# A change to a kernel

A Trainium2 kernel in raw Bass. Each change is traced through the code before it is run; then its result is given, and at the end why.

## The inputs

From the reference program:

~~~python
kernel_name = 'mk_adj_preln_d2_adj_r2_9b021c'
_drawn_inputs = setup_inputs
def setup_inputs(seed: int=0):
    np.random.seed(seed)
    _w = jnp.asarray
    def _rec_inputs():
        import jax
        import jax.numpy as jnp
        _gk = jax.random.key(seed)
        x = -0.0005207 + 1.001 * jax.random.normal(jax.random.fold_in(_gk, 1), (8192, 128), jnp.float32)
        _a = jax.random.bernoulli(jax.random.fold_in(_gk, 2), 0.00195312, (8192, 8192))
        _a = jnp.logical_or(_a, jnp.swapaxes(_a, -1, -2))
        _a = jnp.logical_or(_a, jnp.eye(8192, dtype=bool))
        adj = _a.astype(jnp.int32)
        return (x, adj)
    x, adj = _rec_inputs()
    def _L0_gnn_setup():
        import jax, jax.numpy as jnp
        import numpy as np
        N = 4096
        F_IN = 128
        F_OUT = 128
        ALPHA = 0.2
        NEG_BIG = -9000000000000000.0
        key = jax.random.key(seed)
        k1, k2, k3, k4 = jax.random.split(key, 4)
        h = jax.random.normal(k1, (N, F_IN), dtype=jnp.float32)
        adj = jax.random.randint(k2, (N, N), 0, 2, dtype=jnp.int32)
        W = jax.random.normal(k3, (F_IN, F_OUT), dtype=jnp.float32) * (1.414 / np.sqrt(F_IN))
        a = jax.random.normal(k4, (2 * F_OUT, 1), dtype=jnp.float32) * (1.414 / np.sqrt(2 * F_OUT))
        return {'h': h, 'adj': adj, 'W': W, 'a': a}
    _L0_gnn_all = _L0_gnn_setup()
    _L0_gnn_in = {k: v for k, v in _L0_gnn_all.items() if k in ('W', 'a')}
    del _L0_gnn_all
    def _L1_gnn_setup():
        import jax, jax.numpy as jnp
        import numpy as np
        N, D, H = (4096, 128, 128)
        KEEP_RATIO = 0.5
        TEMP = 1.0
        COS_EPS = 0.0001
        NEG = -9000000000000000.0
        def _cos_normalize(x):
            n = jnp.linalg.norm(x, axis=-1, keepdims=True)
            return x / jnp.maximum(n, COS_EPS)
        key = jax.random.key(seed)
        k1, k2, k3, k4 = jax.random.split(key, 4)
        features = jax.random.normal(k1, (N, D), dtype=jnp.float32)
        adj = jax.random.randint(k2, (N, N), 0, 2, dtype=jnp.int32)
        Wq = jax.random.normal(k3, (H, D), dtype=jnp.float32) * 0.001
        Wk = jax.random.normal(k4, (H, D), dtype=jnp.float32) * 0.001
        return {'features': features, 'adj': adj, 'Wq': Wq, 'Wk': Wk}
    _L1_gnn_all = _L1_gnn_setup()
    _L1_gnn_in = {k: v for k, v in _L1_gnn_all.items() if k in ('Wq', 'Wk')}
    del _L1_gnn_all
    return {'x': x, 'adj': adj, 'L0_gnn_W': _L0_gnn_in['W'], 'L0_gnn_a': _L0_gnn_in['a'], 'L1_gnn_Wq': _L1_gnn_in['Wq'], 'L1_gnn_Wk': _L1_gnn_in['Wk']}
def setup_inputs(seed=0):
    import zlib
    import numpy as np
    out = dict(_drawn_inputs(seed))
    spreads = {}
    factors = {}
    for name, (base, spread) in spreads.items():
        noise = np.random.default_rng([zlib.crc32(name.encode()), seed]).standard_normal(out[name].shape)
        drawn = base * np.exp(spread * noise) if base else spread * noise
        out[name] = jnp.asarray(drawn.astype(out[name].dtype))
    for name, factor in factors.items():
        out[name] = (out[name] * factor).astype(out[name].dtype)
    return out
~~~

## The kernel

This version passes the check below. Parts that the changes do not touch are left out, as marked.

~~~python
import numpy as np
import concourse.bass as bass
from concourse import mybir
from contextlib import ExitStack
F32, F16, I32 = mybir.dt.float32, mybir.dt.float16, mybir.dt.int32
ALU = mybir.AluOpType
ACT = mybir.ActivationFunctionType
AX = mybir.AxisListType
N, D, P = 8192, 128, 128
T = N // P
IW = 512
NI = N // IW
# ... lines 13 to 18 left out
NC0 = N // C0
# ... lines 20 to 32 left out
LIFT_V = 4.0
BELOW = 1.0 - 2.0 ** -11
EMPTY = 2.0 ** -110
COS_EPS = 1e-4
ZT = 4
ZR = 4
# ... lines 39 to 48 stand in the diff
EPI1 = ("some", "max", "recip", "scale", "keep", "kept", "lows", "y")
def graph_layers(nc, x, adj, w, wt, a, wqk, wkq, out):
    ctx = ExitStack()
    with ctx:
        def sb(name, shape, dt=F32):
            return ctx.enter_context(nc.sbuf_tensor(name, shape, dt))
        def sem(name):
            return ctx.enter_context(nc.semaphore(name))
# ... lines 57 to 62 left out
        w_scale = sb("w_scale", [P, 6])
# ... lines 64 to 69 left out
        small = sb("small", [P, 5, T])
# ... lines 71 to 88 left out
        adj_ring = ring[:, 0:RING, :].bitcast(I32)
# ... lines 90 to 104 left out
        k_row_sb = scratch[0:FOLDS[1], 14 * IW:14 * IW + P]
# ... lines 106 to 110 left out
        norms = ab_col
        q_scale = th_col
        k_scale = f_col
# ... lines 114 to 123 left out
        bank = ctx.enter_context(nc.psum_tensor("bank", [P, 8, 512], F32))
# ... lines 125 to 160 left out
        s_x1w = sem("x1_written")
# ... lines 162 to 165 left out
        s_wtop = sem("weight_tops_ready")
        s_wk = sem("weight_split_step")
        s_ht = sem("ht_ready")
        s_hc = sem("ht_copied")
        s_qk = sem("qk_ready")
# ... lines 171 to 176 stand in the diff
        s_rw = sem("key_factor_rows_written")
        s_rk = sem("key_factors_in")
        s_kt = sem("keys_ready")
        s_ks = sem("keys_scaled")
        s_hi = sem("keys_high")
# ... lines 182 to 194 left out
        def acc0(par, it):
            b, k = 3 * par + it // 3, it % 3
            return bank[:, b, k * (D + 1):(k + 1) * (D + 1)]
        def acc0_group(par, b):
            n = min(3, IT0 - 3 * b)
            return bank[:, 3 * par + b, 0:n * (D + 1)].rearrange("p (n c) -> p n c", n=n)
        def ht_bank(g):
            return bank[:, 6 + g % 2, :].bitcast(F16)
        def qk_pair(g):
            return 0 if g < EARLY else 2 * ((g - EARLY) % 2) if g < LATE else 6
        def qk_banks(g):
            b = qk_pair(g)
            return bank[:, b:b + 2, :].rearrange("p b n -> p (b n)")
        def squares(g):
            return sq_ring[:, g % 2, :] if g < LATE else r_ring[:, 0, :]
        def key_bank(i):
            return bank[:, 4 if i == 0 else 6 if i == 1 else 4 + 2 * ((i - 1) % 2), :]
        def both(g):
            return q_buf[:, :, bass.ds(g * IW, IW)]
        def acc1(par, it):
            return bank[:, 4 + 2 * par + it // 2, (it % 2) * UW:(it % 2) * UW + D + 1]
        def acc1_wide(par, it):
            return bank[:, 4 + 2 * par + it // 2, 0:UW]
# ... lines 218 to 222 left out
            return slot(k, F16).rearrange("p (b j n s) -> p b j n s", b=2, j=2, s=2)[:, :, :, :, 1 - part]
        def chunks0(chunk):
            for c in range(NC0):
                chunk(c, c % 2)
        def chunks1(chunk):
# ... lines 228 to 234 stand in the diff
                q = slice(X_GROUPS[i] * IW, X_GROUPS[i + 1] * IW)
                sp.dma_start(xs[:, q], x[:, q]).then_inc(s_x[i], 16)
            load_x(0)
            load_x(1)
            sp.dma_start(w_ext[:, 0:D], w).then_inc(s_w, 16)
# ... lines 240 to 246 left out
            def load0(c, j, k):
                sp.dma_start(slot(k, I32).rearrange("p (b j n) -> p b j n", b=2, j=1),
# ... lines 249 to 262 left out
            def chunk(c, par):
                first = isinstance(c, int) and c == 0
                last = isinstance(c, int) and c == NC0 - 1
# ... lines 266 to 269 left out
                if not first:
                    group(0)
                if not (first or last):
# ... lines 273 to 276 left out
                if first:
# ... lines 278 to 280 left out
            for k in range(RING):
                sp.wait_ge(s_used, NC0 * U0 - RING0 + k + 1)
                load1(0, k, k)
            sp.wait_ge(s_rr, 1)
            sp.dma_start(k_rows[0:FOLDS[1], :], k_row_sb).then_inc(s_rw, 16)
            sp.wait_ge(s_rw, 16)
            sp.wait_ge(s_p, NC0 * U0)
            sp.dma_start(e_t, k_rows.rearrange("t p -> (t p)")[0:IW].rearrange("(o n) -> o n", o=1)
                         .to_broadcast([P, IW])).then_inc(s_rk, 16)
            def chunk1(i, par):
                first = isinstance(i, int) and i == 0
# ... lines 292 to 295 left out
                if not first:
                    group(0)
                if first:
                    for g in range(1, G1):
                        group(g)
                    sp.wait_ge(s_rr, 2)
                    sp.dma_start(k_rows[FOLDS[1]:T, :], k_rows_sb[FOLDS[1]:T, :]).then_inc(s_rw, 16)
# ... lines 303 to 307 left out
        def _(pool):
# ... lines 309 to 314 left out
            for g in range(TG):
# ... lines 316 to 319 left out
                nc.gpsimd.tensor_scalar(h_ring[:, g % 2, 3 * P:4 * P], xs[:, t * P:(t + 1) * P],
                                        rstd[:, t:t + 1], nbias[:, t:t + 1], ALU.mult, ALU.add).then_inc(s_h1p, 1)
            pool.wait_ge(s_ab, 5)
            nc.gpsimd.partition_all_reduce(ab_top[:, :], ab_max[:, :], P, bass.bass_isa.ReduceOp.max).then_inc(s_top, 1)
            nc.gpsimd.tensor_copy(ident16[:, :], ident[:, :]).then_inc(s_ident, 1)
# ... lines 325 to 337 stand in the diff
            nc.scalar.activation(w_ext[:, D:VW], bank[:, 7, 0:2], ACT.Copy).then_inc(s_wa_sb, 1)
            def copy_h1t(g, start=False):
                act.wait_ge(s_h1t, g + 1)
                if not start:
                    act.wait_ge(s_wh, g - 1)
                nc.scalar.activation(ht_ring[:, g % 2, :], bank[:, g % 2, :], ACT.Relu,
                                     accum_out=h_sums[:, g:g + 1]).then_inc(s_h1c, 1)
            def evac1(g):
                act.wait_ge(s_wh, g + 1)
                for b in range(2):
                    src = bank[:, 2 + 2 * (g % 2) + b, 0:2 * VW].rearrange("p (n c) -> p n c", n=2)
                    ins = nc.scalar.activation(v0[:, 4 * g + 2 * b:4 * g + 2 * b + 2, :], src, ACT.Copy)
                ins.then_inc(s_whc, 1)
            def root1(q):
                act.wait_ge(s_stat, len(LN) * q + LN.index("var") + 1)
                nc.scalar.activation(small[:, 4, 16 * q:16 * q + 16], small[:, 3, 16 * q:16 * q + 16],
# ... lines 354 to 366 left out
            def mask0(c, u):
# ... lines 368 to 370 left out
                nc.scalar.activation(slot(k), slot(k, I32), ACT.Sign).then_inc(s_sg, 1)
            mask0(0, 0)
            act.wait_ge(s_vsum, 1)
            nc.scalar.activation(v_sum[:, 0:D], bank[:, 6, 0:D], ACT.Copy).then_inc(s_vsum, 1)
            act.wait_ge(s_at, 1)
            act.wait_ge(s_ab, 13)
            nc.scalar.activation(at_sb, bank[0:T, 7, 0:P], ACT.Exp, bias=shift[0:T, 1:2]).then_inc(s_atc, 1)
# ... lines 378 to 384 left out
            def sizes():
                act.wait_ge(s_w, 64)
                nc.scalar.activation(w_tmp[:, 0:2 * D], wqk_sb[:, :], ACT.Abs, accum_out=w_scale[:, 0:1]).then_inc(s_wsum, 1)
                act.wait_ge(s_m0, 1)
                nc.scalar.activation(m_sb[:, :], bank[:, 7, 0:D], ACT.Copy).then_inc(s_wk, 1)
                nc.scalar.activation(w_tmp[:, 2 * D:3 * D], bank[:, 7, 0:D], ACT.Abs, accum_out=w_scale[:, 1:2]).then_inc(s_wsum, 1)
# ... lines 391 to 396 left out
            def epilogue(c, par):
                at = lambda step: len(EPI0) * c + EPI0.index(step) + 1
                def quotient():
# ... lines 400 to 404 left out
                    if not (isinstance(c, int) and c == NC0 - 1):
# ... lines 406 to 411 left out
                def root():
                    act.wait_ge(s_ev, at("x1"))
                    act.dma_start(x1_dram[:, bass.ds(c * C0, C0)], xs[:, bass.ds(c * C0, C0)]).then_inc(s_x1w, 16)
                    act.wait_ge(s_ev, at("var"))
                    nc.scalar.activation(small[:, 4, 0:IT0], small[:, 3, 0:IT0], ACT.Sqrt,
# ... lines 417 to 432 left out
            def chunk(c, par):
                first = isinstance(c, int) and c == 0
                if first:
                    parts = {2 * (q - ZR) + 2: (lambda q=q: value_high(q)) for q in range(ZR, T // ZT)}
                    parts[25] = lambda: preset(1)
# ... lines 438 to 442 left out
                else:
                    parts = dict(zip((5, 9, 13, 17), epilogue(c - 1, 1 - par)))
                    if c == 1:
                        parts[24] = sizes
                for u in range(2 if first else 0, U0):
                    mask0(c, u)
                    if u in parts:
                        parts[u]()
            chunks0(chunk)
            act.wait_ge(s_x1w, 16 * (NC0 - 1))
            def square(g):
                act.wait_ge(s_qk, g + 1)
                if g > LATE:
                    act.wait_ge(s_red, g)
                elif 2 <= g < LATE:
                    act.wait_ge(s_hs, g - 1)
                nc.scalar.activation(squares(g), qk_banks(g), ACT.Square).then_inc(s_sq, 1)
            def key_high(i):
                act.wait_ge(s_ks, i + 1)
                nc.scalar.activation(k_buf[:, 0, i * IW:(i + 1) * IW], e_t, ACT.Copy).then_inc(s_hi, 1)
            def load_factors(i):
                act.wait_ge(s_lo, i)
                act.wait_ge(s_rw, 16 if i * IT1 < FOLDS[1] else 32)
                row = k_rows.rearrange("t p -> (t p)")[i * IW:(i + 1) * IW].rearrange("(o n) -> o n", o=1)
                act.dma_start(e_t, row.to_broadcast([P, IW])).then_inc(s_rk, 16)
            quotient, exponential, ln_root, normalised = epilogue(NC0 - 1, 1)
            for g in range(EARLY):
# ... lines 470 to 487 stand in the diff
                for hf in halves:
                    act.wait_ge(s_s, 2 * n + hf + 1)
                    for m in range(2):
                        j = 4 * (n % (T // 4)) + 2 * hf + m
                        ins = nc.scalar.activation(p_ring[:, k, (2 * hf + m) * IW:(2 * hf + m + 1) * IW],
                                                   bank[:, 2 * hf + m, :], ACT.Exp, scale=q_scale[:, j:j + 1])
# ... lines 494 to 508 left out
                    act.dma_start(out[:, bass.ds(i * IW, IW)], e_y).then_inc(s_out, 16)
                return quotient, store
            def residual(i):
                if i == 0:
                    act.wait_ge(s_red, NI)
                act.dma_start(e_x1, x1_dram[:, bass.ds(i * IW, IW)]).then_inc(s_fin, 16)
# ... lines 515 to 521 stand in the diff
                             (2, 3): lambda: load_factors(i + 2)}
                    if i + 1 >= NI:
                        parts.pop((0, 2))
# ... lines 525 to 532 stand in the diff
                        n = RING * (G1 * i + g) + k
# ... lines 534 to 539 stand in the diff
                            parts[g, k]()
            chunks1(chunk1)
            high_part(NI * RING * G1 - 1, RING - 1)
            for part in epilogue1(NI - 1, 1):
                part()
            act.wait_ge(s_out, 16 * NI)
        @block.vector
        def _(dve):
            V = nc.vector
            def variance(stats, lo, hi, at, done):
                me, mo = stats[:, lo:hi, 1], stats[:, lo:hi, 4]
                qe, qo = stats[:, lo:hi, 2], stats[:, lo:hi, 5]
                diff, total, sq, var = (small[:, i, lo:hi] for i in range(4))
                V.tensor_tensor(diff, me, mo, ALU.subtract).then_inc(done, 1)
                V.tensor_tensor(total, me, mo, ALU.add).then_inc(done, 1)
                V.tensor_tensor(sq, qe, qo, ALU.add).then_inc(done, 1)
                dve.wait_ge(done, at("m2"))
                V.tensor_tensor(var, diff, diff, ALU.mult).then_inc(done, 1)
                dve.wait_ge(done, at("dsq"))
                V.tensor_scalar(var, var, 0.25, EPS, ALU.mult, ALU.add).then_inc(done, 1)
                dve.wait_ge(done, at("between"))
                V.scalar_tensor_tensor(var, sq, 1.0 / D, var, ALU.mult, ALU.add).then_inc(done, 1)
            def scale_bias(lo, hi, at, done):
                V.reciprocal(rstd[:, lo:hi], small[:, 4, lo:hi]).then_inc(done, 1)
                dve.wait_ge(done, at("rstd"))
                V.scalar_tensor_tensor(nbias[:, lo:hi], small[:, 1, lo:hi], -0.5, rstd[:, lo:hi],
                                       ALU.mult, ALU.mult).then_inc(done, 1)
            def norm1(g):
                if g >= 2:
                    dve.wait_ge(s_h1t, g - 1)
                for k in range(3):
                    t = 4 * g + k
                    ins = V.tensor_scalar(h_ring[:, g % 2, k * P:(k + 1) * P], xs[:, t * P:(t + 1) * P],
                                          rstd[:, t:t + 1], nbias[:, t:t + 1], ALU.mult, ALU.add)
# ... lines 574 to 609 left out
            V.tensor_scalar(ab_col[:, 0, :], v0[:, :, D], 1.0 - ALPHA, None, ALU.mult).then_inc(s_ab, 1)
            V.tensor_scalar(ab_col[:, 1, :], v0[:, :, D + 1], ALPHA - 1.0, None, ALU.mult).then_inc(s_ab, 1)
# ... lines 612 to 624 left out
            V.scalar_tensor_tensor(shift[:, 2:3], top_b, ALPHA - 1.0, top_a, ALU.mult, ALU.subtract).then_inc(s_ab, 1)
            dve.wait_ge(s_ab, 9)
            V.tensor_scalar(shift[:, 1:2], shift[:, 0:1], -1.0, LIFT, ALU.mult, ALU.add).then_inc(s_ab, 1)
            dve.wait_ge(s_ab, 11)
            V.tensor_tensor(f_col[:, :], f_col[:, :], v0[:, :, D + 1], ALU.add).then_inc(s_ab, 1)
            dve.wait_ge(s_ab, 12)
            V.scalar_tensor_tensor(shift[:, 3:4], shift[:, 2:3], 0.0, top_b, ALU.max, ALU.add).then_inc(s_ab, 1)
            dve.wait_ge(s_ab, 15)
            V.tensor_scalar(shift[:, 4:5], shift[:, 3:4], -1.0, LIFT_V, ALU.mult, ALU.add).then_inc(s_ab, 1)
            def split_words(word, x, done, first):
                halves = word.bitcast(F16).rearrange("p (n s) -> p n s", s=2)
                V.tensor_scalar(halves[:, :, 1], x, BELOW, None, ALU.mult).then_inc(done, 1)
                dve.wait_ge(done, first)
                V.tensor_tensor(halves[:, :, 0], x, halves[:, :, 1], ALU.subtract).then_inc(done, 1)
# ... lines 639 to 644 left out
            def value_scaled(q):
# ... lines 646 to 648 left out
                V.tensor_tensor(vz_ring[:, q % ZR, :, :], v0[:, ZT * q:ZT * q + ZT, 0:D + 1], f4,
                                ALU.mult).then_inc(s_vz, 1)
# ... lines 651 to 655 left out
            def epilogue(c, par):
# ... lines 657 to 663 left out
                def negative():
                    dve.wait_ge(s_free, c + 1)
                    V.tensor_scalar(e_buf, z_buf, 0.0, None, ALU.min).then_inc(s_ev, 1)
                def residual():
                    dve.wait_ge(s_ea, 3 * c + 1)
                    V.scalar_tensor_tensor(z_buf, z_buf, 0.0, e_buf, ALU.max, ALU.add).then_inc(s_ev, 1)
                    dve.wait_ge(s_ev, at("elu"))
                    x1 = xs[:, bass.ds(c * C0, C0)]
                    V.scalar_tensor_tensor(x1, z_buf, -1.0, x1, ALU.add, ALU.add).then_inc(s_ev, 1)
# ... lines 673 to 680 left out
                def scales():
                    dve.wait_ge(s_ea, 3 * c + 2)
                    scale_bias(0, IT0, at, s_ev)
                def split():
                    dve.wait_ge(s_ea, 3 * c + 3)
                    h8 = h_buf.rearrange("p (t f) -> p t f", f=D)
                    hi = u_buf[:, bass.ds(c * IT0, IT0), 0:D]
                    V.tensor_copy(hi, h8).then_inc(s_ev, 1)
# ... lines 689 to 694 stand in the diff
                V.tensor_scalar(tops, tops, TINY, 1.0 / W_TOP, ALU.max, ALU.mult).then_inc(s_wk, 1)
                dve.wait_ge(s_wk, 2)
                V.reciprocal(scales, tops).then_inc(s_wk, 1)
                dve.wait_ge(s_wk, 3)
                for src, tmp, col in ((wqk_sb, 0, 4), (m_sb, 2 * D, 5)):
                    n = src.shape[1]
                    V.tensor_scalar(w_tmp16[:, 2 * tmp:2 * tmp + n], src[:, :], w_scale[:, col:col + 1], None,
                                    ALU.mult).then_inc(s_wk, 1)
                dve.wait_ge(s_wk, 5)
                for src, tmp, col in ((wqk_sb, 0, 4), (m_sb, 2 * D, 5)):
                    n = src.shape[1]
                    V.scalar_tensor_tensor(w_tmp16[:, 2 * tmp + n:2 * tmp + 2 * n], src[:, :], w_scale[:, col:col + 1],
                                           w_tmp16[:, 2 * tmp:2 * tmp + n], ALU.mult, ALU.subtract).then_inc(s_wk, 1)
                V.tensor_tensor(w_scale[:, 1:2], w_scale[:, 4:5], w_scale[:, 4:5], ALU.mult).then_inc(s_wk, 1)
                dve.wait_ge(s_wk, 8)
                V.tensor_scalar(w_scale[:, 0:1], w_scale[:, 1:2], (LIFT_H * COS_EPS) ** 2, None, ALU.mult).then_inc(s_wk, 1)
# ... lines 711 to 713 left out
                V.tensor_tensor(w_scale[:, 1:2], w_scale[:, 1:2], w_scale[:, 3:4], ALU.mult).then_inc(s_wk, 1)
            def chunk(c, par):
                first = isinstance(c, int) and c == 0
                if first:
                    parts = {2 * (q - ZR) + 1: (lambda q=q: value_scaled(q)) for q in range(ZR, T // ZT)}
                    parts |= {2 * (q - ZR) + 2: (lambda q=q: value_low(q)) for q in range(ZR, T // ZT)}
# ... lines 720 to 724 left out
                else:
                    parts = dict(zip((3, 7, 10, 11, 15, 19), epilogue(c - 1, 1 - par)))
                    if c == 1:
                        parts[27] = split_weights
                dve.wait_ge(s_rin[par], 8 * c + 16 - 8 * par)
                dve.nop(nofuse=True)
                for u in range(U0):
# ... lines 732 to 734 left out
                    dve.nop(nofuse=True)
                    for jj in range(2):
                        half = words0(k)[:, :, jj, :]
                        ins = V.scalar_tensor_tensor(half, r_ring[:, par, :].rearrange("p (b n) -> p b n", b=2),
                                                     th_word[:, 2 * u + jj:2 * u + jj + 1], half, ALU.max, ALU.mult)
# ... lines 740 to 752 stand in the diff
                    src = half_ring[:, g % 2, :]
                else:
                    dve.wait_ge(s_sq, g + 1)
# ... lines 756 to 791 stand in the diff
                dve.wait_ge(s_kt, i + 1)
                dve.wait_ge(s_rk, 16 * (i + 1))
                V.tensor_tensor(e_t, key_bank(i), e_t, ALU.mult).then_inc(s_ks, 1)
            def key_low(i):
                dve.wait_ge(s_hi, i + 1)
# ... lines 797 to 838 stand in the diff
                V.scalar_tensor_tensor(p_ring[:, k, :], adj_ring[:, k, :], 0.0, p_ring[:, k, :],
                                       ALU.is_gt, ALU.mult).then_inc(s_m, 1)
            def low_part(n, k):
                dve.wait_ge(s_ph, n + 1)
                V.tensor_tensor(hl_buf[:, 1, k, :], p_ring[:, k, :], hl_buf[:, 0, k, :],
                                ALU.subtract).then_inc(s_pl, 1)
            def epilogue1(i, par):
                at = lambda step: len(EPI1) * i + EPI1.index(step) + 1
                s = bank[:, 4 + 2 * par:6 + 2 * par, D:D + UW + 1:UW]
                c4 = lambda row: den[:, row, 0:IT1]
                c22 = lambda row: c4(row).rearrange("p (b n) -> p b n", b=2)
                def factors():
                    dve.wait_ge(s_pv, RING * G1 * (i + 1))
                    V.tensor_scalar(c22(1), s, 0.0, 0.5 / LIFT_H, ALU.is_gt, ALU.mult).then_inc(s_fv, 1)
                    V.tensor_scalar(c22(0), s, TINY, None, ALU.max).then_inc(s_fv, 1)
                    dve.wait_ge(s_fv, at("max"))
                    V.reciprocal(c4(2), c4(0)).then_inc(s_fv, 1)
                    dve.wait_ge(s_fv, at("recip"))
                    V.tensor_tensor(c4(3), c4(2), c4(1), ALU.mult).then_inc(s_fv, 1)
                    V.tensor_scalar(c4(0), c4(1), -1.0, 1.0 / LIFT_H, ALU.mult, ALU.add).then_inc(s_fv, 1)
                def kept():
# ... lines 860 to 865 left out
                    for it in range(IT1):
                        f = slice(it * P, (it + 1) * P)
                        ins = V.scalar_tensor_tensor(e_y[:, f], e_h[:, f], den[:, 0, it:it + 1], e_x1[:, f],
                                                     ALU.mult, ALU.add)
                    ins.then_inc(s_fv, 1)
                def total():
                    dve.wait_ge(s_fv, at("kept"))
                    dve.wait_ge(s_ofree, i + 1)
                    for it in range(0, IT1, 2):
                        f = slice(it * P, (it + 1) * P)
                        ins = V.scalar_tensor_tensor(e_y[:, f], acc1_wide(par, it)[:, D + 2:UW], den[:, 3, it:it + 1],
                                                     e_y[:, f], ALU.mult, ALU.add)
                    ins.then_inc(s_fv, 1)
                    dve.wait_ge(s_fv, at("lows"))
                    V.tensor_tensor(e_y, e_y, e_t, ALU.add).then_inc(s_fv, 1)
                return factors, kept, total
            def chunk1(i, par):
                first = isinstance(i, int) and i == 0
                parts = {}
                if not first:
                    some, kept, total = epilogue1(i - 1, 1 - par)
                    parts = {(0, 1): lambda: key_scaled(i + 1), (0, 2): lambda: key_low(i + 1), (0, 3): some, (1, 1): kept,
                             (1, 3): total}
                    if i + 1 >= NI:
# ... lines 890 to 905 stand in the diff
                        n = RING * turn + k
                        mask(n, k, turn)
                        if not (first and g == k == 0):
                            low_part(n - 1, (k - 1) % RING)
                        if (g, k) in parts:
                            parts[g, k]()
# ... lines 912 to 916 left out
        def _(pe):
            mm = nc.tensor.matmul
            pe.wait_ge(s_w, 64)
            mm(bank[:, 7, 0:2], wt_sb[:, :], a_sb[:, :], start=True, stop=True).then_inc(s_wa, 1)
            pe.wait_ge(s_ident, 2)
            def transpose(dst, src, done):
                for k in range(4):
                    f = slice(k * P, (k + 1) * P)
                    ins = nc.tensor.transpose(dst[:, f], src[:, f], ident[:, :])
                ins.then_inc(done, 1)
            def t1(g, r, start=False):
# ... lines 928 to 931 left out
                transpose(bank[:, r, :], h_ring[:, r, :], s_h1t)
            def project(g, r, start=False):
# ... lines 934 to 936 left out
                for k in range(4):
                    ins = mm(bank[:, 2 + 2 * r + k // 2, (k % 2) * VW:(k % 2 + 1) * VW],
# ... lines 939 to 954 left out
            mm(bank[:, 6, 0:D], h_sums[:, TG:TG + 1].to_broadcast([P, P]), w_ext[:, 0:D],
               start=True, stop=True).then_inc(s_vsum, 1)
            pe.wait_ge(s_ab, 8)
            nc.tensor.transpose(bank[0:T, 7, 0:P], ab_col[:, 0, :], ident[:, :]).then_inc(s_at, 1)
            pe.wait_ge(s_whc, T // 4)
            pe.wait_ge(s_const, 2)
            parts = ((0, 0), (0, 1), (1, 0))
            def t2(g):
                pe.wait_ge(s_ev, len(EPI0) * (g // 2) + EPI0.index("lo") + 1)
                if g == 0:
# ... lines 965 to 972 stand in the diff
                                                  u_buf[:, 4 * g + k, part * (D + 2):part * (D + 2) + D], ident16[:, :])
                ins.then_inc(s_ht, 1)
            def qk(g):
                pe.wait_ge(s_hc, g + 1 if g < LATE else (g | 1) + 1)
                if g == 0:
                    pe.wait_ge(s_wk, 12)
                    pe.wait_ge(s_free, NC0 - 1)
# ... lines 980 to 986 stand in the diff
                else:
                    pe.wait_ge(s_sq, g if g % 2 else g - 2)
                for k in range(4):
                    for x, (hs, ws) in enumerate(parts):
                        ins = mm(qk_banks(g)[:, k * 2 * D:(k + 1) * 2 * D],
                                 q_buf[:, hs, g * IW + k * P:g * IW + (k + 1) * P], wqk16[:, ws, :],
                                 start=(x == 0), stop=(x == 2))
                ins.then_inc(s_qk, 1)
# ... lines 995 to 1001 stand in the diff
                ins.then_inc(s_tr, 1)
            def keys(i):
                if i >= 3:
                    pe.wait_ge(s_fv, len(EPI1) * (i - 3) + EPI1.index("lows") + 1)
                elif i == 2:
                    pe.wait_ge(s_ks, 2)
                elif i == 1:
                    pe.wait_ge(s_sq, NI)
                for x, (hs, ms) in enumerate(parts):
                    ins = mm(key_bank(i), m16[:, ms, :], q_buf[:, hs, i * IW:(i + 1) * IW], start=(x == 0), stop=(x == 2))
                ins.then_inc(s_kt, 1)
# ... lines 1013 to 1020 stand in the diff
                        if last and u in early:
                            for step, which in early[u]:
                                step(which)
                        if peeled and k == 0 and not first:
                            pe.wait_ge(s_pre, c)
                        if first:
                            pe.wait_ge(s_vl, 4 * g + k // 2 + 1)
                        pe.wait_ge(s_p, U0 * c + u + 1)
                        for jj in range(2):
                            j = 2 * u + jj
                            for it in range(IT0):
                                f = slice((it % 4) * P, (it % 4 + 1) * P)
                                for ps, us in parts:
# ... lines 1034 to 1037 left out
                if first:
# ... lines 1039 to 1042 left out
                if c == 1:
                    pe.wait_ge(s_wkq, 16)
                    mm(bank[:, 7, 0:D], wkq_sb[:, 0:D], wkq_sb[:, D:2 * D], start=True, stop=True).then_inc(s_m0, 1)
                if last:
                    for g in range(1, G0):
                        group(g)
                else:
                    with pe.Fori(0, G0 - 2) as h:
# ... lines 1051 to 1063 stand in the diff
                for hf in halves:
                    if start:
                        pe.wait_ge(s_sq, LATE - 1 + hf)
                    else:
                        pe.wait_ge(s_e, 2 * (n - 1) + hf + 1)
                    for m in range(2):
                        j = 4 * (RING * g + k) + 2 * hf + m
                        for x, (qs, ks) in enumerate(parts):
                            ins = mm(bank[:, 2 * hf + m, :], q_buf[:, qs, bass.ds(j * P, P)],
                                     k_buf[:, ks, bass.ds(i * IW, IW)], start=(x == 0), stop=(x == 2))
                    ins.then_inc(s_s, 1)
            def values(i, q, k, par, head=False, tail=False):
                n = RING * G1 * i + q
                pe.wait_ge(s_pl, n + 1)
                for m in range(4):
                    j = 4 * q + m
                    for it in range(IT1):
                        f = slice(m * IW + it * P, m * IW + (it + 1) * P)
# ... lines 1082 to 1085 left out
                        for ps, us in parts[2:] if it % 2 == 0 else parts:
                            o = acc1(par, it)[:, 0:D + 1 - us]
                            v = u_buf[:, bass.ds(j, 1), us * (D + 2):us * (D + 2) + D + 1 - us]
                            ins = mm(o, hl_buf[:, ps, k, f], v.rearrange("p o c -> p (o c)"), start=False,
                                     stop=tail and m == 3 and (ps, us) == (1, 0), skip_group_check=True)
                ins.then_inc(s_pv, 1)
            def chunk1(i, par):
                first = isinstance(i, int) and i == 0
# ... lines 1094 to 1101 stand in the diff
                        pe.wait_ge(s_ks, i + 2)
                    if q >= LAG:
                        values(i, q - LAG, (q - LAG) % RING, par, head=(q == LAG))
                    elif not first:
                        values(i - 1, RING * G1 - LAG + q, RING - LAG + q, 1 - par, tail=(q == LAG - 1))
                    if q in late:
                        for step, which in late[q]:
                            step(which)
                if first:
# ... lines 1111 to 1144 left out
~~~

## The check

Each version is built for the chip and then run in the instruction-level simulator with its race detector on. The run must end, and the outputs must be finite and agree with the reference within bounds. A version can fail by a data race, a semaphore race, a deadlock, NaN or inf, wrong values, a read of memory that it has not written, or a refusal by the build. The simulator fills memory that was never written with NaN and refuses most reads of bytes that still belong to an earlier tile.

## Change 1, to the kernel above

~~~diff
--- before.py
+++ after.py
@@ -39,10 +39,10 @@
 TINY = 1e-30
 LIFT_H = 64.0
 W_TOP = 4096.0
-EARLY = 4
-LATE = 12
-FOLDS = (0, 16, 48, T)
-ROOT_STEPS = 15
+EARLY = 5
+LATE = 14
+FOLDS = (0, 16, 56, T)
+ROOT_STEPS = 12
 ROOT_GUESS = 0x5F3759DF
 LN = ("diff", "total", "m2", "dsq", "between", "var", "rstd", "nbias")
 EPI0 = ("den", "neg", "elu", "x1", "stats") + LN + ("hi", "lo")
@@ -171,6 +171,7 @@
         s_sq = sem("squares_ready")
         s_hs = sem("half_sums_ready")
         s_red = sem("norm_sums_ready")
+        s_guess = sem("root_guess_step")
         s_nf = sem("norm_factors_step")
         s_tr = sem("key_factors_transposed")
         s_rr = sem("key_factor_rows_copied")
@@ -228,7 +229,7 @@
             for i in range(NI):
                 chunk(i, i % 2)
         SN0 = NC0 * G0
-        ROOT_READY = {FOLDS[b] // 4: ROOT_STEPS * b + 13 for b in range(len(FOLDS) - 1)}
+        ROOT_READY = {FOLDS[b] // 4: ROOT_STEPS * b + 10 for b in range(len(FOLDS) - 1)}
         @block.sync
         def _(sp):
             def load_x(i):
@@ -325,13 +326,40 @@
             pool.wait_ge(s_wsum, 2)
             nc.gpsimd.partition_all_reduce(w_scale[:, 2:4], w_scale[:, 0:2], P,
                                            bass.bass_isa.ReduceOp.max).then_inc(s_wtop, 1)
-            for g in range(LATE):
+            def factors(b):
+                cols = slice(FOLDS[b], FOLDS[b + 1])
+                x, y, t = norms[:, :, cols], small[:, 0:2, cols], small[:, 2:4, cols]
+                done = ROOT_STEPS * b
+                pool.wait_ge(s_guess, 3 * b + 3)
+                nc.gpsimd.tensor_scalar(x, x, -0.5, None, ALU.mult).then_inc(s_nf, 1)
+                for turn in range(3):
+                    pool.wait_ge(s_nf, done + 3 * turn + 1)
+                    nc.gpsimd.tensor_tensor(t, y, y, ALU.mult).then_inc(s_nf, 1)
+                    pool.wait_ge(s_nf, done + 3 * turn + 2)
+                    nc.gpsimd.tensor_tensor(t, t, x, ALU.mult).then_inc(s_nf, 1)
+                    pool.wait_ge(s_nf, done + 3 * turn + 3)
+                    if turn < 2:
+                        nc.gpsimd.scalar_tensor_tensor(y, t, 1.5, y, ALU.add, ALU.mult).then_inc(s_nf, 1)
+                    else:
+                        nc.gpsimd.scalar_tensor_tensor(q_scale[:, cols], t[:, 0, :], 1.5, y[:, 0, :], ALU.add,
+                                               ALU.mult).then_inc(s_nf, 1)
+                        nc.gpsimd.scalar_tensor_tensor(k_scale[:, cols], t[:, 1, :], 1.5, y[:, 1, :], ALU.add,
+                                               ALU.mult).then_inc(s_nf, 1)
+                pool.wait_ge(s_nf, done + 11)
+                nc.gpsimd.tensor_scalar(k_scale[:, cols], k_scale[:, cols], w_scale[:, 1:2], None, ALU.mult).then_inc(s_nf, 1)
+            def half_sums(g):
                 pool.wait_ge(s_sq, g + 1)
                 if g >= 2:
                     pool.wait_ge(s_red, g - 1)
                 pairs = sq_ring[:, g % 2, :].rearrange("p (v f) -> p v f", f=D)
                 nc.gpsimd.tensor_tensor(half_ring[:, g % 2, :].rearrange("p (v f) -> p v f", f=D // 2),
                                         pairs[:, :, 0:D // 2], pairs[:, :, D // 2:D], ALU.add).then_inc(s_hs, 1)
+            for g in range(LATE):
+                half_sums(g)
+                if g == EARLY - 1:
+                    factors(0)
+            factors(1)
+            factors(2)
         @block.scalar
         def _(act):
             act.wait_ge(s_wa, 1)
@@ -470,18 +498,18 @@
                 square(g)
             nc.scalar.activation(warm[:, :], ident[:, 0:1], ACT.Exp)
             quotient()
-            square(4)
+            square(5)
             exponential()
             nc.scalar.activation(warm[:, :], ident[:, 0:1], ACT.Sqrt)
-            square(5)
             square(6)
+            square(7)
             ln_root()
-            square(7)
+            square(8)
             normalised()
             nc.scalar.activation(warm[:, :], ident[:, 0:1], ACT.Exp)
-            square(8)
+            square(9)
             key_high(0)
-            for g in range(9, LATE):
+            for g in range(10, LATE):
                 square(g)
             act.wait_ge(s_hw, 16 * NC0)
             def exps(n, k, halves=(0, 1)):
@@ -515,7 +543,7 @@
                 act.dma_start(e_h, h_dram[:, bass.ds(i * IW, IW)]).then_inc(s_fin, 16)
             def chunk1(i, par):
                 first = isinstance(i, int) and i == 0
-                parts = {}
+                parts, ahead = {}, {}
                 if not first:
                     quotient, store = epilogue1(i - 1, 1 - par)
                     parts = {(0, 2): lambda: key_high(i + 1), (1, 1): quotient, (2, 1): store, (2, 2): lambda: residual(i),
@@ -525,8 +553,8 @@
                     if i + 2 >= NI:
                         parts.pop((2, 3))
                 else:
-                    parts = {(0, 1): lambda: square(12), (0, 2): lambda: load_factors(1), (0, 3): lambda: square(13),
-                             (1, 2): lambda: square(14), (1, 3): lambda: square(15), (2, 3): lambda: key_high(1),
+                    ahead = {1: lambda: square(14), 4: lambda: square(15)}
+                    parts = {(0, 2): lambda: load_factors(1), (2, 2): lambda: key_high(1),
                              (3, 1): lambda: load_factors(2), (3, 2): lambda: residual(0)}
                 for g in range(G1):
                     for k in range(RING):
@@ -534,6 +562,8 @@
                         if n in ROOT_READY:
                             act.wait_ge(s_nf, ROOT_READY[n])
                         exps(n, k)
+                        if n in ahead:
+                            ahead[n]()
                         if not (first and g == k == 0):
                             high_part(n - 1, (k - 1) % RING)
                         if (g, k) in parts:
@@ -689,6 +719,13 @@
                     dve.wait_ge(s_ev, at("hi"))
                     V.tensor_tensor(u_buf[:, bass.ds(c * IT0, IT0), D + 2:UW], h8, hi, ALU.subtract).then_inc(s_ev, 1)
                 return denominators, negative, residual, moments, scales, split
+            def copy_ht(g):
+                if g == 0:
+                    dve.wait_ge(s_x1w, 16 * (NC0 - 1))
+                if g == 12:
+                    dve.wait_ge(s_x1w, 16 * NC0)
+                dve.wait_ge(s_ht, g + 1)
+                V.tensor_copy(both(g), ht_bank(g).rearrange("p (s n) -> p s n", s=2)).then_inc(s_hc, 1)
             def split_weights():
                 dve.wait_ge(s_wtop, 1)
                 tops, scales = w_scale[:, 2:4], w_scale[:, 4:6]
@@ -740,13 +777,9 @@
                     ins.then_inc(s_p, 1)
                     if u in parts:
                         parts[u]()
+                    if c == NC0 - 1 and u in (27, 29):
+                        copy_ht((u - 27) // 2)
             chunks0(chunk)
-            dve.wait_ge(s_x1w, 16 * (NC0 - 1))
-            def copy_ht(g):
-                if g == LATE:
-                    dve.wait_ge(s_x1w, 16 * NC0)
-                dve.wait_ge(s_ht, g + 1)
-                V.tensor_copy(both(g), ht_bank(g).rearrange("p (s n) -> p s n", s=2)).then_inc(s_hc, 1)
             def norm_sums(g):
                 if g < LATE:
                     dve.wait_ge(s_hs, g + 1)
@@ -756,36 +789,19 @@
                     src = squares(g)
                 V.reduce_sum(norms[:, :, 4 * g:4 * g + 4].rearrange("p s t -> p t s"),
                              src.rearrange("p (t s f) -> p t s f", t=4, s=2), AX.X).then_inc(s_red, 1)
-            def factors(b):
+            def guess(b):
                 cols = slice(FOLDS[b], FOLDS[b + 1])
                 x, y, t = norms[:, :, cols], small[:, 0:2, cols], small[:, 2:4, cols]
-                done = ROOT_STEPS * b
                 dve.wait_ge(s_red, FOLDS[b + 1] // 4)
-                V.tensor_scalar(x, x, w_scale[:, 0:1], None, ALU.max).then_inc(s_nf, 1)
-                dve.wait_ge(s_nf, done + 1)
-                V.tensor_scalar(t.bitcast(I32), x.bitcast(I32), 1, None, ALU.logical_shift_right).then_inc(s_nf, 1)
-                dve.wait_ge(s_nf, done + 2)
-                V.tensor_scalar(y.bitcast(I32), t.bitcast(I32), -1, ROOT_GUESS, ALU.mult, ALU.add).then_inc(s_nf, 1)
-                V.tensor_scalar(x, x, -0.5, None, ALU.mult).then_inc(s_nf, 1)
-                for turn in range(3):
-                    dve.wait_ge(s_nf, done + 3 * turn + 4)
-                    V.tensor_tensor(t, y, y, ALU.mult).then_inc(s_nf, 1)
-                    dve.wait_ge(s_nf, done + 3 * turn + 5)
-                    V.tensor_tensor(t, t, x, ALU.mult).then_inc(s_nf, 1)
-                    dve.wait_ge(s_nf, done + 3 * turn + 6)
-                    if turn < 2:
-                        V.scalar_tensor_tensor(y, t, 1.5, y, ALU.add, ALU.mult).then_inc(s_nf, 1)
-                    else:
-                        V.scalar_tensor_tensor(q_scale[:, cols], t[:, 0, :], 1.5, y[:, 0, :], ALU.add,
-                                               ALU.mult).then_inc(s_nf, 1)
-                        V.scalar_tensor_tensor(k_scale[:, cols], t[:, 1, :], 1.5, y[:, 1, :], ALU.add,
-                                               ALU.mult).then_inc(s_nf, 1)
-                dve.wait_ge(s_nf, done + 14)
-                V.tensor_scalar(k_scale[:, cols], k_scale[:, cols], w_scale[:, 1:2], None, ALU.mult).then_inc(s_nf, 1)
+                V.tensor_scalar(x, x, w_scale[:, 0:1], None, ALU.max).then_inc(s_guess, 1)
+                dve.wait_ge(s_guess, 3 * b + 1)
+                V.tensor_scalar(t.bitcast(I32), x.bitcast(I32), 1, None, ALU.logical_shift_right).then_inc(s_guess, 1)
+                dve.wait_ge(s_guess, 3 * b + 2)
+                V.tensor_scalar(y.bitcast(I32), t.bitcast(I32), -1, ROOT_GUESS, ALU.mult, ALU.add).then_inc(s_guess, 1)
             def copy_rows(b):
                 dve.wait_ge(s_tr, b + 1)
                 if b == 0:
-                    V.tensor_copy(k_row_sb, bank[0:FOLDS[1], 2, 0:P]).then_inc(s_rr, 1)
+                    V.tensor_copy(k_row_sb, bank[0:FOLDS[1], 5, 0:P]).then_inc(s_rr, 1)
                 else:
                     V.tensor_copy(k_rows_sb, bank[0:T, 7, 0:P]).then_inc(s_rr, 1)
             def key_scaled(i):
@@ -797,42 +813,44 @@
                 V.tensor_tensor(k_buf[:, 1, i * IW:(i + 1) * IW], e_t, k_buf[:, 0, i * IW:(i + 1) * IW],
                                 ALU.subtract).then_inc(s_lo, 1)
             denominators, negative, residual, moments, scales, split = epilogue(NC0 - 1, 1)
-            copy_ht(0)
-            copy_ht(1)
+            copy_ht(2)
             norm_sums(0)
-            copy_ht(2)
+            copy_ht(3)
             norm_sums(1)
-            copy_ht(3)
+            copy_ht(4)
             norm_sums(2)
-            copy_ht(4)
+            copy_ht(5)
             norm_sums(3)
-            copy_ht(5)
-            factors(0)
+            guess(0)
+            norm_sums(4)
+            copy_ht(6)
             denominators()
+            copy_ht(7)
+            negative()
+            copy_ht(8)
+            residual()
             copy_rows(0)
-            negative()
-            copy_ht(6)
-            residual()
-            copy_ht(7)
-            norm_sums(4)
+            norm_sums(5)
             moments()
-            copy_ht(8)
-            norm_sums(5)
-            scales()
             copy_ht(9)
             norm_sums(6)
+            scales()
             copy_ht(10)
+            norm_sums(7)
+            copy_ht(11)
+            norm_sums(8)
             key_scaled(0)
-            norm_sums(7)
             split()
             key_low(0)
-            copy_ht(11)
-            norm_sums(8)
+            norm_sums(9)
             copy_ht(12)
-            norm_sums(9)
+            norm_sums(10)
             copy_ht(13)
-            for g in range(10, LATE):
+            for g in range(11, LATE):
                 norm_sums(g)
+            guess(1)
+            copy_ht(14)
+            copy_ht(15)
             def mask(n, k, turn):
                 dve.wait_ge(s_e, 2 * n + 2)
                 dve.wait_ge(s_adj[k], 16 * (SN0 + turn + 1))
@@ -890,16 +908,11 @@
                         parts.pop((0, 1))
                         parts.pop((0, 2))
                 else:
-                    def copies():
-                        norm_sums(13)
-                        copy_ht(14)
-                        copy_ht(15)
-                    def last_keys():
-                        key_low(1)
-                        copy_rows(1)
-                    parts = {(0, 0): lambda: factors(1), (0, 2): lambda: norm_sums(12), (1, 0): copies,
-                             (1, 3): lambda: norm_sums(14), (2, 0): lambda: norm_sums(15), (2, 1): lambda: factors(2),
-                             (2, 2): lambda: key_scaled(1), (3, 0): last_keys}
+                    def last_sums():
+                        norm_sums(15)
+                        guess(2)
+                    parts = {(0, 3): lambda: norm_sums(14), (1, 1): last_sums, (2, 1): lambda: key_scaled(1),
+                             (2, 3): lambda: key_low(1), (3, 0): lambda: copy_rows(1)}
                 for g in range(G1):
                     for k in range(RING):
                         turn = G1 * i + g
@@ -965,8 +978,6 @@
                     pe.wait_ge(s_ident, 3)
                 if g >= 2:
                     pe.wait_ge(s_hc, g - 1)
-                if g >= LATE + 2:
-                    pe.wait_ge(s_sq, LATE + 2)
                 for part in range(2):
                     for k in range(4):
                         ins = nc.tensor.transpose(ht_bank(g)[:, part * IW + k * P:part * IW + (k + 1) * P],
@@ -980,7 +991,6 @@
                 elif g <= EARLY:
                     pe.wait_ge(s_sq, g)
                 elif g == EARLY + 1:
-                    pe.wait_ge(s_rr, 1)
                     pe.wait_ge(s_free, NC0)
                 elif g < LATE:
                     pe.wait_ge(s_sq, g - 1)
@@ -995,7 +1005,7 @@
             def transpose_factors(b):
                 pe.wait_ge(s_nf, ROOT_STEPS * (b + 1))
                 if b == 0:
-                    dst = bank[0:FOLDS[1], 2, 0:P]
+                    dst = bank[0:FOLDS[1], 5, 0:P]
                     ins = nc.tensor.transpose(dst, k_scale[:, 0:FOLDS[1]], ident[:, :])
                 else:
                     ins = nc.tensor.transpose(bank[0:T, 7, 0:P], k_scale[:, :], ident[:, :])
@@ -1013,8 +1023,8 @@
             def chunk(c, par):
                 first = isinstance(c, int) and c == 0
                 last = c == NC0 - 1
-                early = {22: ((t2, 0), (t2, 1)), 27: ((qk, 0), (t2, 2)), 28: ((qk, 1), (t2, 3)),
-                         29: ((qk, 2), (t2, 4)), 30: ((qk, 3), (t2, 5))} if last else {}
+                early = {22: ((t2, 0), (t2, 1)), 27: ((qk, 0), (t2, 2)), 28: ((qk, 1), (t2, 3)), 29: ((qk, 2), (t2, 4)),
+                         30: ((qk, 3), (t2, 5)), 31: ((qk, 4), (t2, 6))} if last else {}
                 def group(g, peeled=False):
                     for k in range(RING0):
                         u = RING0 * g + k
@@ -1051,13 +1061,14 @@
                         group(h + 1)
                     group(G0 - 1)
             chunks0(chunk)
-            qk(4)
-            t2(6)
-            transpose_factors(0)
-            for g in range(5, LATE):
+            qk(5)
+            t2(7)
+            for g in range(6, LATE):
                 qk(g)
                 t2(g + 2)
-                if g == 8:
+                if g == 6:
+                    transpose_factors(0)
+                if g == 9:
                     keys(0)
             def scores(i, g, k, start, halves=(0, 1)):
                 n = RING * (G1 * i + g) + k
@@ -1094,8 +1105,7 @@
                 if 1 <= i <= NI - 2:
                     keys(i + 1)
                 pe.wait_ge(s_lo, i + 1)
-                late = {0: ((qk, 12),), 2: ((qk, 13),), 3: ((t2, 14), (t2, 15)), 5: ((qk, 14),), 6: ((qk, 15),),
-                        8: ((keys, 1),), 10: ((transpose_factors, 2),)} if first else {}
+                late = {0: ((qk, 14),), 3: ((qk, 15),), 7: ((keys, 1),), 10: ((transpose_factors, 2),)} if first else {}
                 def unit(q):
                     scores(i, q // RING, q % RING, first and q == 0)
                     if q == LAG and 1 <= i <= NI - 2:
~~~

### Trace

1. Hunks in order.
 - Constants: EARLY 5, LATE 14, FOLDS (0,16,56,T), ROOT_STEPS 12. These feed `qk_pair`, `squares`, `copy_rows` and the waits.
 - New semaphore `s_guess`; `ROOT_READY` offset 10.
 - Pool gains `factors(b)` on norms, small, q_scale and k_scale, run after half_sums(4) and at the end.
 - ACT: squares renumbered; squares 14 and 15 move to `ahead` at n = 1 and 4.
 - DVE: `copy_ht` moved up, with copies 0 and 1 inside the last chunk at u = 27 and 29; `factors` shrinks to `guess`; `copy_rows(0)` reads bank 5; tail reordered; chunk1 parts reduced.
 - PE: `t2` loses its s_sq wait; qk(EARLY+1) loses its s_rr wait; the fold 0 transpose goes to bank 5; `early` gains u = 31; tail loop starts at 6; `late` reduced.

2. Count of `s_nf` per fold on Pool: the -0.5 multiply gives 1; turn 0 gives 2, 3, 4; turn 1 gives 5, 6, 7; turn 2 gives 8, 9, then q_scale 10 and k_scale 11; the last multiply gives 12. `pool.wait_ge(s_nf, done + 11)` and ROOT_STEPS = 12 agree. ROOT_READY is {0: 10, 4: 22, 14: 34}, the q_scale write of each fold. Each dependent Pool pair has a wait, which the Trainium skill's GPSIMD page asks for when cores differ. All operands are SBUF. Whether the builder takes `scalar_tensor_tensor` on this engine the Trainium skill does not say; nothing printed speaks against it.

3. Does `small` clash? guess(0) and factors(0) use rows 0 to 3, columns 0:16. The epilogue's `moments()` writes the same rows at 0:IT0. On DVE `copy_rows(0)` stands before `moments()` and waits s_tr 1, which PE posts after s_nf ≥ 12. Ordered. Folds 1 and 2 take columns 16:56 and 56:64, away from 0:8.

4. Copies inside the last chunk. t2(0) and t2(1) run on PE at u = 22. PE at u = 27 runs qk(0), waiting s_hc ≥ 1; DVE gives it after its own u = 27. PE at u = 28 needs s_hc ≥ 2, from DVE u = 29. The older order had DVE run through u = 31 while PE stood at 27, so the ring holds enough. `if g == 12` waits for all x1 stores: t2 pairs two g per chunk, so C0 = 1024; if q_buf lies over xs (its declaration is left out), part 1 of g starts at xs column 4096 + 256g, and 12 gives 7168, the last chunk's start. The constant fits.

5. Deadlock walk of the tail. PE u = 31: qk(4) needs s_hc 5 and s_sq 4, both reachable (copy_ht(4) follows norm_sums(1)). t2(6) is before `denominators()` and serves copy_ht(6). qk(5) needs s_hc 6, s_sq 5. t2(7) serves copy_ht(7). qk(6) needs s_hc 7 and s_free 8, from ACT quotient (the release line is left out). t2(8) serves copy_ht(8). transpose_factors(0) needs Pool's fold 0, which needs guess(0) and, ahead of it on Pool, half_sums(4), which waits s_sq 5. DVE `residual()` needs ACT exponential, after square(5), after qk(5). norm_sums(5) needs half_sums(5), behind Pool factors(0). No circle there.

6. Later: ln_root sits after square(7), which needs qk(7): s_hc 8, s_sq 6. `scales()` waits for it. keys(0) follows t2(11); qk(9) needs s_hc 10, and copy_ht(9) is before `scales()`. copy_ht(11) needs t2(11), whose wait is s_hc 10. normalised follows square(8), so `split()` moves; t2(14) waits for `split()`'s result, which precedes copy_ht(12). guess(1) waits s_red 14, met by norm_sums(13). It drains.

7. Bank 5 for the fold 0 transpose: acc0 par 1 owns banks 3 to 5, released by s_free ≥ NC0, waited for by qk(6) earlier on PE. keys(0) uses bank 4. acc1 par 0 takes banks 4 and 5 with values gated by s_pl, which DVE posts after `copy_rows(0)`. Clean.

8. QK bank rotation. `qk_pair(g)` is `2 * ((g - EARLY) % 2)` for 5 ≤ g < 14: g = 5 → banks 0, 1; 6 → 2, 3; 7 → 0, 1; 11 → 0, 1; 12 → 2, 3; 13 → (8 % 2) = 0, banks 0, 1. Reuse inside the loop: qk(7) waits s_sq ≥ 6, so square(5) is done; qk(13) waits s_sq ≥ 12, so square(11) on banks 0, 1 is done. The loop is right.

9. Who takes these banks next? `scores(0, 0, 0, start=True)` writes `bank[:, 2 * hf + m, :]`: hf = 0 → banks 0, 1; hf = 1 → banks 2, 3. Its wait is `pe.wait_ge(s_sq, LATE - 1 + hf)`: hf = 0 waits s_sq ≥ 13, hf = 1 waits ≥ 14. With the old constants, LATE - EARLY = 8: qk(10) held banks 0, 1, qk(11) banks 2, 3, and waits 11 and 12 matched. Now the difference is 9, odd. s_sq ≥ 13 means square(12) is complete, the reader of banks 2, 3. Banks 0, 1 hold qk(13), read by square(13), which raises s_sq to 14. Half 0 waits one too little.

10. Does some other wait cover it? Between qk(13) and the scores PE runs t2(15), which waits s_hc ≥ 14 (copy_ht(13)); that DVE copy precedes norm_sums(11) and needs only qk(11)'s successor t2(13). Then `pe.wait_ge(s_lo, 1)`, key_low(0), on DVE before norm_sums(9). s_ev for t2(15) comes from `split()`. No printed wait needs square(13). `keys(i + 1)` is skipped at i = 0. Unit 0's late qk(14) comes after the scores. ACT's square(13) itself waits for qk(13) to finish, so it begins late, while PE is released by square(12). PE can write banks 0, 1 by matmul before or during ACT's read: an unordered write after read in the same banks, and a bank collision by the Trainium skill's PSUM page.

11. Remaining places. square(14) writes r_ring with no wait beyond s_qk 15, and qk(14) wants s_hc 16, so banks 6, 7 are copied out. qk(15) wants s_sq 15, given by `ahead[1]`; it sits at unit 3 after exps(1) can run. square(15) waits s_red 15 from norm_sums(14) at DVE (0, 3), before exps(4)'s follower. guess(2) at (1, 1) comes before n = 14. keys(1) wants s_sq 16, reached. No deadlock.

12. Weighing: the first fault met is the start of the scores, where the parity of LATE - EARLY flipped and the hf = 0 wait lets PE overwrite banks 0, 1 while square(13)'s read is unordered. The missing order holds on every schedule, so a race detector should report it; wrong norms would be only its consequence. Forecast: data race on PSUM.

Verdict before the run: it fails with a data race (chance of passing: 4 in 100).

### Result

The version was refused by the build.

~~~text
ValueError: I-2441: Engine Pool is invalid for TensorScalarPtr instruction. Must be DVE. A scalar_tensor_tensor runs only on the Vector engine (DVE), and the compiler refuses the program. Use nc.vector.scalar_tensor_tensor
  line 1151, in kernel: graph_layers(nc, *args)
  line 308, in graph_layers: @block.gpsimd
  line 360, in _: factors(0)
  line 342, in factors: nc.gpsimd.scalar_tensor_tensor(y, t, 1.5, y, ALU.add, ALU.mult).then_inc(s_nf, 1)
~~~

## Trying a fix

The message says that `scalar_tensor_tensor` is refused on Pool. Its traceback names the first such call in `factors(0)`, `y = (t + 1.5) * y`; the `q_scale` and `k_scale` calls have the same form. The change set this off by moving `factors` from `nc.vector` to `nc.gpsimd`. Keeping it on Pool requires the add as `tensor_scalar` and the product as `tensor_tensor`, with a wait between. Turns then post 2 to 5, 6 to 9 and 10 to 14, with `q_scale` at 13 and `k_scale` at 14; the final multiply posts 15. Hence ROOT_STEPS is 15, the ready offset 13 and the last wait 14. Moving the calls back to DVE would undo the purpose. Steps 8 to 10 also hold: `scores` half 0 needs `s_sq` 14 after `square(13)`.

~~~diff
--- before.py
+++ after.py
@@ -43,5 +43,5 @@
 LATE = 14
 FOLDS = (0, 16, 56, T)
-ROOT_STEPS = 12
+ROOT_STEPS = 15
 ROOT_GUESS = 0x5F3759DF
 LN = ("diff", "total", "m2", "dsq", "between", "var", "rstd", "nbias")
@@ -230,5 +230,5 @@
                 chunk(i, i % 2)
         SN0 = NC0 * G0
-        ROOT_READY = {FOLDS[b] // 4: ROOT_STEPS * b + 10 for b in range(len(FOLDS) - 1)}
+        ROOT_READY = {FOLDS[b] // 4: ROOT_STEPS * b + 13 for b in range(len(FOLDS) - 1)}
         @block.sync
         def _(sp):
@@ -334,17 +334,17 @@
                 nc.gpsimd.tensor_scalar(x, x, -0.5, None, ALU.mult).then_inc(s_nf, 1)
                 for turn in range(3):
-                    pool.wait_ge(s_nf, done + 3 * turn + 1)
+                    pool.wait_ge(s_nf, done + 4 * turn + 1)
                     nc.gpsimd.tensor_tensor(t, y, y, ALU.mult).then_inc(s_nf, 1)
-                    pool.wait_ge(s_nf, done + 3 * turn + 2)
+                    pool.wait_ge(s_nf, done + 4 * turn + 2)
                     nc.gpsimd.tensor_tensor(t, t, x, ALU.mult).then_inc(s_nf, 1)
-                    pool.wait_ge(s_nf, done + 3 * turn + 3)
+                    pool.wait_ge(s_nf, done + 4 * turn + 3)
+                    nc.gpsimd.tensor_scalar(t, t, 1.5, None, ALU.add).then_inc(s_nf, 1)
+                    pool.wait_ge(s_nf, done + 4 * turn + 4)
                     if turn < 2:
-                        nc.gpsimd.scalar_tensor_tensor(y, t, 1.5, y, ALU.add, ALU.mult).then_inc(s_nf, 1)
+                        nc.gpsimd.tensor_tensor(y, t, y, ALU.mult).then_inc(s_nf, 1)
                     else:
-                        nc.gpsimd.scalar_tensor_tensor(q_scale[:, cols], t[:, 0, :], 1.5, y[:, 0, :], ALU.add,
-                                               ALU.mult).then_inc(s_nf, 1)
-                        nc.gpsimd.scalar_tensor_tensor(k_scale[:, cols], t[:, 1, :], 1.5, y[:, 1, :], ALU.add,
-                                               ALU.mult).then_inc(s_nf, 1)
-                pool.wait_ge(s_nf, done + 11)
+                        nc.gpsimd.tensor_tensor(q_scale[:, cols], t[:, 0, :], y[:, 0, :], ALU.mult).then_inc(s_nf, 1)
+                        nc.gpsimd.tensor_tensor(k_scale[:, cols], t[:, 1, :], y[:, 1, :], ALU.mult).then_inc(s_nf, 1)
+                pool.wait_ge(s_nf, done + 14)
                 nc.gpsimd.tensor_scalar(k_scale[:, cols], k_scale[:, cols], w_scale[:, 1:2], None, ALU.mult).then_inc(s_nf, 1)
             def half_sums(g):
@@ -1075,5 +1075,5 @@
                 for hf in halves:
                     if start:
-                        pe.wait_ge(s_sq, LATE - 1 + hf)
+                        pe.wait_ge(s_sq, LATE)
                     else:
                         pe.wait_ge(s_e, 2 * (n - 1) + hf + 1)
~~~

Pool already runs `tensor_scalar` and `tensor_tensor` in this kernel, so the refusal should go. Fifteen posts per fold match the transposes' waits, and thirteen cover `q_scale`. `square(13)` runs before the first `exps`, so waiting for count 14 closes the bank overwrite without a circle. The risk is a further hazard that the build refusal hid, above all in the aliased scratch buffers whose declarations are left out. A pass is more likely than not. Chance of passing: 66 in 100.

The patched version passed the check.

The run confirms that the split calls build and that the patched version, which was not run on a chip, agrees with the reference. It cures the refusal and keeps the refinement on Pool, at three more Pool operations and waits per fold. The `scores` wait was patched in the same run, so its race was never shown. For half 1 on banks 2 and 3, `s_sq` 13 would do, but the wait for `LATE` there adds no order: half 0 comes first on the same engine and has already waited for that count.

## Why change 1 failed

The deciding rule is the builder's, and the message states it: a `scalar_tensor_tensor` runs only on the Vector engine. In the kernel before the change the refinement stood under `V.`, the engine that the rule requires, so the fused form was legal there. The product (t + 1.5)·y is kept by the split.

On a chip. The build refuses this version, so no program exists and nothing reaches a chip.

The trace in hindsight. The forecast was wrong. Step 2 reached the deciding lines and let them go with "nothing printed speaks against it". It checked that the operands lie in SBUF and recounted 12 increments correctly, but treated an open engine question as closed. The printed code gave a warning: every printed `scalar_tensor_tensor` in the kernel before the change is called through `V`, while Pool's printed elementwise arithmetic there uses `tensor_scalar` and `tensor_tensor`. That is a hint, and the builder's own rule decides it.

Steps 8 to 10 trace a real gap in the printed waits: half 0 of the first scores waits for `s_sq` 13, while `square(13)`, the reader of banks 0 and 1, brings it to 14. No run showed this race. The patched version does not have it, since it waits for `LATE`, which is 14. Step 12 called this race the first fault met, but a build refusal comes before any simulated access.

To carry over. When a block moves from the Vector engine to Pool, check each operation, and not only where its operands lie, against what the builder accepts on Pool: `scalar_tensor_tensor` is refused there. If it is split into two operations, recount every semaphore threshold that depends on the block.
